# A change to a kernel

A Trainium2 kernel in raw Bass. Each change is traced through the code before it is run; then its result is given, and at the end why.

## The inputs

From the reference program:

~~~python
kernel_name = 'mk_adj_preln_d2_adj_r2_0d8f07'
~~~

The reference program's inputs, by name, type and shape:

~~~text
x: float32 [64, 128, 512]
adj: int32 [64, 128, 128]
L0_gnn_weight: float32 [512, 512]
L0_gnn_wq: float32 [512, 512]
L0_gnn_wk: float32 [512, 512]
L1_gnn_Wq: float32 [512, 512]
L1_gnn_bq: float32 [512]
L1_gnn_Wk: float32 [512, 512]
L1_gnn_bk: float32 [512]
L1_gnn_Wv: float32 [512, 512]
L1_gnn_bv: float32 [512]
L1_gnn_Wo: float32 [512, 512]
L1_gnn_bo: float32 [512]
~~~

## The kernel

This version passes the check below. Parts that the changes do not touch are left out, as marked.

~~~python
from contextlib import ExitStack
import concourse.bass as bass
from concourse import mybir
F32 = mybir.dt.float32
F32R = mybir.dt.float32r
I32 = mybir.dt.int32
ALU = mybir.AluOpType
ACT = mybir.ActivationFunctionType
AXIS = mybir.AxisListType
P = 128
D = 512
C = D // P
HEADS = 16
DH = D // HEADS
HC = P // DH
PAIR = 2
UNITS = C * PAIR
SLOTS = 4
SCALE = float(DH) ** -0.5
EPS = 1e-5
BIG = 1e38
def graph_layers_kernel(nc, x, xT, adj, adjT, w0, wq0T, wk0T, wq1, bq1, wk1, bk1, wv1, bv1, wo1, bo1, out):
    graphs = x.shape[0]
    pairs = graphs // PAIR
# ... lines 25 to 27 left out
    out_pairs = out.rearrange("(g b) n d -> g n b d", b=PAIR)
    norm_rows = nc.dram_tensor("norm_rows", [2, PAIR, P], F32)
    ctx = ExitStack()
    with ctx:
        def sb(name, shape, dtype=F32):
            return ctx.enter_context(nc.sbuf_tensor(name, shape, dtype))
        def sem(name):
            return ctx.enter_context(nc.semaphore(name))
        def parts(name):
            return sb(name + "_hi", [P, C, D], F32R), sb(name + "_lo", [P, C, D], F32R)
# ... lines 38 to 41 left out
        v_hi, v_lo = parts("wv")
        o_hi, o_lo = parts("wo")
        bq = sb("bq", [P, C])
        bk = sb("bk", [P, C])
        bv = sb("bv", [P, C])
# ... lines 47 to 49 left out
        xs = sb("xs", [P, 2, PAIR, D])
# ... lines 51 to 69 left out
        hT1_hi = sb("hT1_hi", [P, C, PAIR, P], F32R)
        hT1_lo = sb("hT1_lo", [P, C, PAIR, P], F32R)
# ... lines 72 to 84 left out
        attT_hi = sb("attT_hi", [P, C, PAIR, P], F32R)
        attT_lo = sb("attT_lo", [P, C, PAIR, P], F32R)
        banks = ctx.enter_context(nc.psum_tensor("banks", [P, 8, D], F32))
        tr_bank = [7, 7, 4, 7, 0, 3, 6, 7]
        qk_bank = [1, 3, 6, 7]
        pv_bank = [4, 5]
        x0_bank, x1_bank, t_bank = [1, 2], [1, 2], [7, 6]
        hw_bank, v_bank, o_bank = [5, 6], [4, 5], [5, 6]
        alpha_bank = 6
        m_bank = [0, 3, 4, 5]
        last_o_bank = [1, 2]
        last_pv_bank = [5, 6]
        w0_in = [sem(f"w0_in{c}") for c in range(C)]
        wraw_in = [sem(f"wraw_in{i}") for i in range(5)]
        bias_in = sem("bias_in")
        zeros_ready = sem("zeros_ready")
        ident_zero = sem("ident_zero")
        ident_ready = sem("ident_ready")
# ... lines 103 to 109 left out
        stored = sem("stored")
# ... lines 111 to 142 left out
        bo_added = sem("bo_added")
# ... lines 144 to 146 left out
        v_done = sem("v_done")
        v_ready = sem("v_ready")
        qk_done = sem("qk_done")
        qk_ready = sem("qk_ready")
# ... lines 151 to 157 left out
        probsT_ready = sem("probsT_ready")
        pv_done = sem("pv_done")
        att_hi_ready = sem("att_hi_ready")
        att_split = sem("att_split")
        o_done = sem("o_done")
        y_ready = sem("y_ready")
        xn0 = xT_sb[:].rearrange("p c b n -> p (c b n)").rearrange("p (b d) -> p b d", b=PAIR)
        def wait(eng, semaphore, g, per_pair, more):
            value = g * per_pair + more
            if not isinstance(value, int) or value > 0:
                eng.wait_ge(semaphore, value)
        wq0T_sb = probs[:, 0:SLOTS].rearrange("p s h k -> p s (h k)")
        wk0T_sb = probs[:, SLOTS:UNITS].rearrange("p s h k -> p s (h k)")
        stage = [wq0T_sb, wk0T_sb, xs[:].rearrange("p a b d -> p (a b) d")]
        split_into = [(w_hi, w_lo), (q_hi, q_lo), (k_hi, k_lo), (v_hi, v_lo), (o_hi, o_lo)]
        W0, WQ, WK, WV, WO = range(5)
        staged = [[stage[2]], [xn1[:], v[:]], [stage[0]], [stage[1]], [stage[0]]]
        def over_pairs(eng, step):
            step(0, 0, False, True, True)
            with eng.Fori(1, pairs - 4, 2) as g:
                step(g, 1, True, True, True)
                step(g + 1, 0, True, True, True)
            step(pairs - 3, 1, True, True, True)
            step(pairs - 2, 0, True, True, False)
            step(pairs - 1, 1, True, False, False)
        def over_pairs_alike(eng, step):
            step(0, False, True, True)
            with eng.Fori(1, pairs - 2, 1) as g:
                step(g, True, True, True)
            step(pairs - 2, True, True, False)
            step(pairs - 1, True, False, False)
        block = ctx.enter_context(nc.Block())
        @block.sync
        def _(sp):
            def load_weight(i, w):
                rows = w.rearrange("(c p) o -> p c o", p=P)
                if len(staged[i]) == 1:
                    sp.dma_start(staged[i][0], rows).then_inc(wraw_in[i], 16)
                else:
                    sp.dma_start(staged[i][0], rows[:, 0:2]).then_inc(wraw_in[i], 16)
                    sp.dma_start(staged[i][1], rows[:, 2:4]).then_inc(wraw_in[i], 16)
# ... lines 199 to 207 left out
            def load_adj(n):
                wait(sp, mask_ready, n, 1, 0)
                sp.wait_ge(x_in, 16)
                sp.dma_start(adj_sb[:], adj_pairs[n]).then_inc(adj_in, 16)
                sp.dma_start(adjT_sb[:], adjT_pairs[n]).then_inc(adj_in, 16)
            def load_x(n, parity):
                wait(sp, x1_ready, n, 2, -2)
                sp.wait_ge(x_in, 16)
                sp.dma_start(x_in_sb[:, parity], x_pairs[n]).then_inc(x_in, 16)
            def load_xT(n):
                wait(sp, hT0_ready, n, 1, 0)
                sp.wait_ge(x_in, 16)
                sp.dma_start(xT_sb[:], xT[n]).then_inc(xT_in, 16)
            def write_norm(n):
                wait(sp, ln_rstd[0], n, 1, 1)
                sp.wait_ge(x_in, 16)
                sp.dma_start(norm_rows[0].rearrange("b n -> n b"), mean_var[:, 0, :, 0],
                             allow_slow_non_contiguous=True).then_inc(row_out, 16)
                sp.dma_start(norm_rows[1].rearrange("b n -> n b"), rstd[:, 0],
                             allow_slow_non_contiguous=True).then_inc(row_out, 16)
            def read_norm(n):
                wait(sp, row_out, n, 32, -32)
                sp.wait_ge(x_in, 16)
                sp.dma_start(norm_row[:].rearrange("p w b n -> p (w b n)"),
                             norm_rows.rearrange("(a w) b n -> a (w b n)", a=1).to_broadcast([P, 2 * PAIR * P])
                             ).then_inc(row_in, 16)
            def store(g, parity):
                wait(sp, y_ready, g, 2, 2)
                sp.wait_ge(x_in, 16)
                sp.dma_start(out_pairs[g], xs[:, parity]).then_inc(stored, 16)
            sp.wait_ge(x_in, 16)
            sp.dma_start(x_in_sb[:, 1], x_pairs[1]).then_inc(x_in, 16)
# ... lines 240 to 245 left out
            def step(g, parity, prev, more, more2):
                if more2:
                    load_x(g + 2, parity)
                    load_xT(g + 2)
                    load_adj(g + 2)
                    write_norm(g + 2)
                if prev:
                    store(g - 1, 1 - parity)
                if more2:
                    read_norm(g + 2)
            over_pairs(sp, step)
            for b in range(PAIR):
                sp.wait_ge(y_ready, 2 * (pairs - 1) + b + 1)
                sp.dma_start(out_pairs[pairs - 1][:, b], xs[:, (pairs - 1) % 2, b]).then_inc(stored, 16)
            sp.wait_ge(stored, 16 * (pairs + 1))
        @block.gpsimd
        def _(pool):
            pool.memset(ident[:], 0.0).then_inc(ident_zero, 1)
            pool.wait_ge(ident_zero, 1)
            pool.affine_select(out=ident[:], in_=ident[:], compare_op=ALU.not_equal, fill=1.0, base=0,
                               pattern=[[-1, P]], channel_multiplier=1).then_inc(ident_ready, 1)
            pool.memset(minus_half[:], -0.5).then_inc(exponent_ready, 1)
            pool.wait_ge(exponent_ready, 1)
            def inverse_root(n, which):
                wait(pool, ln_var[which], n, 1, 1)
                pool.tensor_tensor(rstd[:, which], var_eps[:, which], minus_half[:],
                                   ALU.pow).then_inc(ln_rstd[which], 1)
            def add_bo(n, parity, prev, ahead):
                wait(pool, xn1_ready, n, 2, 2)
                if ahead:
                    wait(pool, hT0_split, n, 1, 2)
                elif prev:
                    wait(pool, probs_ready, n, UNITS, 0)
                pool.tensor_tensor(xs[:, parity], xs[:, parity],
                                   bo[:].rearrange("p (a d) -> p a d", a=1).to_broadcast([P, PAIR, D]),
                                   ALU.add).then_inc(bo_added, 1)
            def centre(n):
                wait(pool, xT_in, n, 16, -16)
                wait(pool, row_in, n, 16, -16)
                pool.tensor_tensor(xT_sb[:].rearrange("p c b n -> p c (b n)"),
                                   xT_sb[:].rearrange("p c b n -> p c (b n)"),
                                   norm_row[:, 0:1].rearrange("p w b n -> p w (b n)").to_broadcast([P, C, PAIR * P]),
                                   ALU.subtract).then_inc(xT_centred, 1)
            inverse_root(0, 0)
            inverse_root(1, 0)
            inverse_root(0, 1)
            pool.wait_ge(bias_in, 16 * 4)
            add_bo(0, 0, False, False)
            def step(g, parity, prev, more, more2):
                if more2:
                    inverse_root(g + 2, 0)
                    centre(g + 2)
                if more:
                    inverse_root(g + 1, 1)
                if more:
                    add_bo(g + 1, 1 - parity, prev, more2)
            over_pairs(pool, step)
        @block.scalar
        def _(act):
# ... lines 305 to 308 left out
            act.dma_start(bv[:], bv1.rearrange("(c p) -> p c", p=P),
                          allow_slow_non_contiguous=True).then_inc(bias_in, 16)
            act.dma_start(bo[:], bo1.rearrange("(a d) -> a d", a=1).to_broadcast([P, D])).then_inc(bias_in, 16)
            def split_hi_weight(i):
                act.wait_ge(wraw_in[i], 16 * len(staged[i]))
                for k, raw in enumerate(staged[i]):
                    part = C // len(staged[i])
                    last = nc.scalar.activation(split_into[i][0][:, k * part:(k + 1) * part], raw, ACT.Copy)
                last.then_inc(split_hi, 1)
            def m_row(r):
                act.wait_ge(m_done, r + 1)
                nc.scalar.activation(m_hi[:, r], banks[:, m_bank[r]], ACT.Copy).then_inc(m_hi_ready, 1)
            def relu_h0(n):
                for k in range(2):
                    wait(act, t0_done, n, 2, k + 1)
                    last = nc.scalar.activation(hT0[:, 2 * k:2 * k + 2].rearrange("p c b n -> p (c b n)"),
                                                banks[:, x0_bank[k]], ACT.Relu)
                last.then_inc(hT0_ready, 1)
            def hi_h0(n):
                wait(act, hT0_ready, n, 1, 1)
                wait(act, hw_done, n, 2, 0)
                nc.scalar.activation(hT0_hi[:], hT0[:], ACT.Copy).then_inc(hT0_hi_ready, 1)
            def copy_t(n, k):
                wait(act, t_done, n, 2, k + 1)
                nc.scalar.activation(tT[:, 2 * k:2 * k + 2].rearrange("p c b n -> p (c b n)"),
                                     banks[:, t_bank[k]], ACT.Copy).then_inc(tT_ready, 1)
            def exp_alpha(n):
                wait(act, alpha_max, n, 1, 1)
                for b in range(PAIR):
                    last = nc.scalar.activation(alphaT[:, b], alphaT[:, b], ACT.Exp,
                                                bias=alpha_nmax[:, b:b + 1],
                                                accum_out=alpha_sum[:, b:b + 1])
                last.then_inc(alpha_exp, 1)
            def scale_hw(n, b):
                wait(act, alpha_ready, n, 1, 1)
                wait(act, hw_done, n, 2, b + 1)
                nc.scalar.activation(hw[:, b], banks[:, hw_bank[b]], ACT.Copy,
                                     scale=alpha_rsum[:, b:b + 1]).then_inc(hw_ready, 1)
            def relu_h1(n):
                for k in range(2):
                    wait(act, t1_done, n, 2, k + 1)
                    nc.scalar.activation(hT1_hi[:, 2 * k:2 * k + 2].rearrange("p c b n -> p (c b n)"),
                                         banks[:, x1_bank[k]], ACT.Relu).then_inc(hT1_hi_ready, 1)
            def copy_v(g, b, nth):
                wait(act, v_done, g, 2, nth + 1)
                nc.scalar.activation(v[:, b], banks[:, v_bank[b]], ACT.Copy).then_inc(v_ready, 1)
            def place_qk(g, c):
                wait(act, qk_done, g, 4, c + 1)
                nc.scalar.activation(qT[:, c].rearrange("p b n -> p (b n)"), banks[:, qk_bank[c], 0:PAIR * P],
                                     ACT.Identity, bias=bq[:, c:c + 1])
                nc.scalar.activation(kT[:, c].rearrange("p b n -> p (b n)"), banks[:, qk_bank[c], PAIR * P:],
                                     ACT.Identity, bias=bk[:, c:c + 1]).then_inc(qk_ready, 1)
            def exp_scores(g, u):
                wait(act, max_ready, g, UNITS, u + 1)
                for j in range(HC):
                    last = nc.scalar.activation(probs[:, u, j], probs[:, u, j], ACT.Exp,
                                                bias=nmax[:, u, j:j + 1], accum_out=sums[:, u, j:j + 1])
                last.then_inc(exp_ready, 1)
            def copy_probsT(g, u):
                wait(act, tr_done, g, UNITS, u + 1)
                nc.scalar.activation(probs[:, u].rearrange("p h q -> p (h q)"), banks[:, tr_bank[u]],
                                     ACT.Copy).then_inc(probsT_ready, 1)
            def att_hi(g, half):
                wait(act, pv_done, g, 2, half + 1)
                for c in (2 * half, 2 * half + 1):
                    cols = slice(c % 2 * PAIR * P, (c % 2 + 1) * PAIR * P)
                    last = nc.scalar.activation(attT_hi[:, c].rearrange("p b n -> p (b n)"),
                                                banks[:, pv_bank[half], cols], ACT.Identity, bias=bv[:, c:c + 1])
                last.then_inc(att_hi_ready, 1)
            relu_h0(0)
            for r in range(C):
# ... lines 380 to 393 left out
            copy_t(1, 1)
            act.wait_ge(bias_in, 16 * 4)
            place_qk(0, 0)
            place_qk(0, 1)
            place_qk(0, 2)
            def step(g, prev, more, more2):
                n = g + 1
                if prev and more:
                    copy_t(n, 0)
                if prev:
                    att_hi(g - 1, 0)
                    att_hi(g - 1, 1)
                exp_scores(g, 0)
                if prev and more:
                    copy_t(n, 1)
                exp_scores(g, 1)
                place_qk(g, 3)
                exp_scores(g, 2)
                copy_probsT(g, 0)
                exp_scores(g, 3)
                if more:
                    exp_alpha(n)
                if not prev:
                    scale_hw(n, 0)
                    scale_hw(n, 1)
                copy_probsT(g, 1)
                if not prev:
                    copy_probsT(g, 2)
                exp_scores(g, 4)
                if prev and more:
                    scale_hw(n, 0)
                if prev and more:
                    scale_hw(n, 1)
                if prev:
                    copy_probsT(g, 2)
                copy_probsT(g, 3)
                if not more:
                    copy_v(g, 1, 0)
                exp_scores(g, 5)
                if more:
                    copy_v(g, 0, 0)
                exp_scores(g, 6)
                if more:
                    copy_v(g, 1, 1)
                    relu_h1(n)
                if prev:
                    exp_scores(g, 7)
                if not more:
                    copy_v(g, 0, 1)
                copy_probsT(g, 4)
                copy_probsT(g, 5)
                copy_probsT(g, 6)
                if not prev:
                    exp_scores(g, 7)
                if not more:
                    att_hi(g, 0)
                if more:
                    place_qk(n, 0)
                if more2:
                    hi_h0(n + 1)
                if more:
                    place_qk(n, 1)
                copy_probsT(g, 7)
                if more:
                    place_qk(n, 2)
            over_pairs_alike(act, step)
            for c in (2, 3):
                act.wait_ge(pv_done, 2 * (pairs - 1) + c)
                nc.scalar.activation(attT_hi[:, c].rearrange("p b n -> p (b n)"),
                                     banks[:, last_pv_bank[c - 2], 0:PAIR * P], ACT.Identity,
                                     bias=bv[:, c:c + 1]).then_inc(att_hi_ready, 1)
        @block.vector
        def _(dve):
            def graph_stats(which, n, rows, b):
                if which == 1:
                    wait(dve, x1_ready, n, 2, b + 1)
                nc.vector.bn_stats(stats[:, which, b], rows[:, b]).then_inc(ln_stats[which], 1)
            def mean_var_eps(which, n):
                wait(dve, ln_stats[which], n, 2, 2)
                dve.sem_inc(stats_seen, 1)
                for b in range(PAIR):
                    nc.vector.bn_aggr(mean_var[:, which, b], stats[:, which, b]).then_inc(ln_aggr[which], 1)
                wait(dve, ln_aggr[which], n, 2, 2)
                nc.vector.tensor_scalar(var_eps[:, which].rearrange("p (b a) -> p b a", a=1),
                                        mean_var[:, which, :, 1:2], EPS, None, ALU.add).then_inc(ln_var[which], 1)
            def norm_apply(which, n, rows, xn):
                wait(dve, ln_rstd[which], n, 1, 1)
                for b in range(PAIR):
                    nc.vector.tensor_scalar(xn[:, b], rows[:, b], mean_var[:, which, b, 0:1],
                                            rstd[:, which, b:b + 1],
                                            ALU.subtract, ALU.mult).then_inc([xn0_ready, xn1_ready][which], 1)
            def norm0_stats(n, parity):
                wait(dve, x_in, n, 16, 16)
                graph_stats(0, n, x_in_sb[:, parity], 0)
                graph_stats(0, n, x_in_sb[:, parity], 1)
                mean_var_eps(0, n)
            def masks(n, parity):
                wait(dve, adj_in, n, 32, 32)
                nc.vector.tensor_scalar(edge[:], adj_sb[:], 0.0, None, ALU.not_equal).then_inc(edge_ready, 1)
                wait(dve, edge_ready, n, 1, 1)
                nc.vector.tensor_reduce(has_edge[:], edge[:], AXIS.X, ALU.max).then_inc(edge_any, 1)
                wait(dve, edge_any, n, 1, 1)
                nc.vector.reciprocal(has_edge_r[:], has_edge[:]).then_inc(edge_rec, 1)
                wait(dve, edge_rec, n, 1, 1)
                nc.vector.scalar_tensor_tensor(low[:], has_edge_r[:], -BIG, has_edge[:], ALU.mult,
                                               ALU.mult).then_inc(low_ready, 1)
                wait(dve, low_ready, n, 1, 1)
                for b in range(PAIR):
                    nc.vector.tensor_scalar(mask_add[:, parity, b], adj_sb[:, b], 0.0, low[:, b:b + 1],
                                            ALU.is_equal, ALU.mult)
                nc.vector.tensor_scalar(edgeT[:], adjT_sb[:], 0.0, None, ALU.not_equal).then_inc(mask_ready, 1)
            def split_h0(n):
                wait(dve, hT0_ready, n, 1, 1)
                nc.vector.tensor_copy(hT0_hi[:], hT0[:]).then_inc(hT0_hi_ready, 1)
                lo_h0(n)
            def scale_h0(n):
                wait(dve, xT_centred, n, 1, -1)
                wait(dve, alpha_done, n, 1, 0)
                nc.vector.scalar_tensor_tensor(
                    hT0[:].rearrange("p c b n -> p c (b n)"), xT_sb[:].rearrange("p c b n -> p c (b n)"), 0.0,
                    norm_row[:, 1:2].rearrange("p w b n -> p w (b n)").to_broadcast([P, C, PAIR * P]),
                    ALU.max, ALU.mult).then_inc(hT0_ready, 1)
            def lo_h0(n):
                wait(dve, hT0_hi_ready, n, 1, 1)
                nc.vector.tensor_tensor(hT0_lo[:], hT0[:], hT0_hi[:].bitcast(F32),
                                        ALU.subtract).then_inc(hT0_split, 1)
            def mask_alpha(n):
                wait(dve, mask_ready, n, 1, 1)
                wait(dve, alpha_done, n, 1, 1)
                nc.vector.scalar_tensor_tensor(alphaT[:].rearrange("p b n -> p (b n)"),
                                               banks[:, alpha_bank, 0:PAIR * P], 0.0,
                                               edgeT[:].rearrange("p b n -> p (b n)"),
                                               ALU.max, ALU.mult).then_inc(alpha_masked, 1)
                wait(dve, alpha_masked, n, 1, 1)
                nc.vector.tensor_reduce(alpha_nmax[:], alphaT[:], AXIS.X, ALU.max,
                                        negate=True).then_inc(alpha_max, 1)
            def alpha_sums(n):
                wait(dve, alpha_exp, n, 1, 1)
                nc.vector.reciprocal(alpha_rsum[:], alpha_sum[:]).then_inc(alpha_ready, 1)
            def residual0(n, parity, b):
                wait(dve, ao_done, n, 2, b + 1)
                wait(dve, stored, n, 16, -16)
                nc.vector.tensor_tensor(xs[:, parity, b], x_in_sb[:, parity, b], banks[:, hw_bank[b]],
                                        ALU.add).then_inc(x1_ready, 1)
            def lo_h1(n, k):
                wait(dve, hT1_hi_ready, n, 2, k + 1)
                nc.vector.scalar_tensor_tensor(
                    hT1_lo[:, 2 * k:2 * k + 2].rearrange("p c b n -> p (c b n)"), banks[:, x1_bank[k]], 0.0,
                    hT1_hi[:, 2 * k:2 * k + 2].rearrange("p c b n -> p (c b n)").bitcast(F32),
                    ALU.max, ALU.subtract).then_inc(hT1_split, 1)
            def mask_scores(g, parity, u):
                i = u % SLOTS
                b = u % PAIR
                wait(dve, score_done, g, 2, u // SLOTS + 1)
                wait(dve, pv_done, g, 2, u // SLOTS - 1)
                mask_b = mask_add[:, parity, b:b + 1].to_broadcast([P, HC, P])
                nc.vector.scalar_tensor_tensor(probs[:, u], banks[:, 0:HC, i * P:(i + 1) * P],
                                               SCALE, mask_b, ALU.mult, ALU.add).then_inc(score_masked, 1)
            def row_max(g, u):
                wait(dve, score_masked, g, UNITS, u + 1)
                nc.vector.tensor_reduce(nmax[:, u], probs[:, u], AXIS.X, ALU.max,
                                        negate=True).then_inc(max_ready, 1)
            def normalise(g, u):
                wait(dve, exp_ready, g, UNITS, u + 1)
                nc.vector.reciprocal(rsums[:, u], sums[:, u]).then_inc(rsum_ready, 1)
                wait(dve, rsum_ready, g, UNITS, u + 1)
                nc.vector.tensor_tensor(probs[:, u], probs[:, u],
                                        rsums[:, u].rearrange("p (h a) -> p h a", a=1).to_broadcast([P, HC, P]),
                                        ALU.mult).then_inc(probs_ready, 1)
            def att_lo(g, half):
                wait(dve, att_hi_ready, g, 2, half + 1)
                for c in (2 * half, 2 * half + 1):
                    cols = slice(c % 2 * PAIR * P, (c % 2 + 1) * PAIR * P)
                    last = nc.vector.scalar_tensor_tensor(attT_lo[:, c].rearrange("p b n -> p (b n)"),
                                                          banks[:, pv_bank[half], cols], bv[:, c:c + 1],
                                                          attT_hi[:, c].rearrange("p b n -> p (b n)").bitcast(F32),
                                                          ALU.add, ALU.subtract)
                last.then_inc(att_split, 1)
            def residual1(g, parity, b, bank_of):
                wait(dve, bo_added, g, 1, 1)
                wait(dve, o_done, g, 2, b + 1)
                nc.vector.tensor_tensor(xs[:, parity, b], xs[:, parity, b], banks[:, bank_of[b]],
                                        ALU.add).then_inc(y_ready, 1)
            def split_lo_weight(i):
                hi, lo = split_into[i]
# ... lines 579 to 583 left out
            def m_row(r):
                dve.wait_ge(m_hi_ready, r + 1)
                nc.vector.tensor_tensor(m_lo[:, r], banks[:, m_bank[r]], m_hi[:, r].bitcast(F32),
                                        ALU.subtract).then_inc(m_ready, 1)
            nc.vector.memset(hw[:, 0], 0.0).then_inc(zeros_ready, 1)
            norm0_stats(0, 0)
            norm_apply(0, 0, x_in_sb[:, 0], xn0)
# ... lines 591 to 617 left out
            def step(g, parity, prev, more, more2):
# ... lines 619 to 639 left out
                row_max(g, 3)
                normalise(g, 1)
                if not prev:
                    normalise(g, 2)
                    normalise(g, 3)
                if prev:
                    residual1(g - 1, 1 - parity, 0, o_bank)
                if prev and more:
                    mask_alpha(n)
                mask_scores(g, parity, 4)
                if prev:
                    normalise(g, 2)
                if not prev:
                    alpha_sums(n)
                row_max(g, 4)
# ... lines 655 to 677 left out
                else:
# ... lines 679 to 683 left out
                    if more:
                        residual0(n, 1 - parity, 1)
                        graph_stats(1, n, xs[:, 1 - parity], 0)
                        graph_stats(1, n, xs[:, 1 - parity], 1)
                        mean_var_eps(1, n)
                    row_max(g, 7)
                    if not more:
                        residual1(g - 1, 1 - parity, 1, o_bank)
                    if more:
                        norm_apply(1, n, xs[:, 1 - parity], xn1)
                    normalise(g, 5)
                    normalise(g, 6)
                    if more:
                        lo_h1(n, 0)
                        lo_h1(n, 1)
                normalise(g, 7)
                if more2:
                    scale_h0(n + 1)
                    lo_h0(n + 1)
                if not more:
                    att_lo(g, 0)
            over_pairs(dve, step)
            for c in (2, 3):
                dve.wait_ge(att_hi_ready, 2 * (pairs - 1) + c)
                nc.vector.scalar_tensor_tensor(attT_lo[:, c].rearrange("p b n -> p (b n)"),
                                               banks[:, last_pv_bank[c - 2], 0:PAIR * P], bv[:, c:c + 1],
                                               attT_hi[:, c].rearrange("p b n -> p (b n)").bitcast(F32),
                                               ALU.add, ALU.subtract).then_inc(att_split, 1)
            residual1(pairs - 1, (pairs - 1) % 2, 0, last_o_bank)
            residual1(pairs - 1, (pairs - 1) % 2, 1, last_o_bank)
        @block.tensor
        def _(pe):
            def by_rows(bank_out, hi, lo, b, weight_hi, weight_lo, first=0, end=C):
                for c in range(first, end):
                    nc.tensor.matmul(bank_out, hi[:, c, b], weight_hi[:, c], start=(c == 0), stop=False)
                    nc.tensor.matmul(bank_out, hi[:, c, b], weight_lo[:, c], start=False, stop=False)
                    last = nc.tensor.matmul(bank_out, lo[:, c, b], weight_hi[:, c], start=False,
                                            stop=(c == C - 1))
                return last
            def by_columns(region, weight_hi, weight_lo, cols, hi, lo, before=None):
                for c in range(C):
                    if before is not None:
                        before(c)
                    h_hi = hi[:, c].rearrange("p b n -> p (b n)")
                    h_lo = lo[:, c].rearrange("p b n -> p (b n)")
                    nc.tensor.matmul(region, weight_hi[:, c, cols], h_hi, start=(c == 0), stop=False)
                    nc.tensor.matmul(region, weight_hi[:, c, cols], h_lo, start=False, stop=False)
                    last = nc.tensor.matmul(region, weight_lo[:, c, cols], h_hi, start=False,
                                            stop=(c == C - 1))
                return last
            def chunk(c):
                return slice(c * P, c * P + P)
            def transpose_x(two_banks, xn, done, b):
# ... lines 737 to 742 left out
            def transpose_x0(n):
                for b in range(PAIR):
                    wait(pe, xn0_ready, n, 2, b + 1)
                    transpose_x(x0_bank, xn0, t0_done, b)
            def project_t(n, k, at_start=False, halves=(0, 1)):
                def m_row_split(r):
                    if at_start:
                        pe.wait_ge(m_ready, r + 1)
                wait(pe, hT0_split, n, 1, 1)
                if k == 0 and not at_start:
                    wait(pe, probsT_ready, n, UNITS, -UNITS)
                elif not at_start:
                    wait(pe, qk_ready, n, 4, -1)
                elif k == 1 and n == 1:
                    wait(pe, x1_ready, n, 2, 0)
# ... lines 758 to 770 left out
            def project_hw(n, b):
                wait(pe, y_ready, n, 2, b - 3)
                if b == 1:
                    wait(pe, alpha_masked, n, 1, 1)
                by_rows(banks[:, hw_bank[b]], hT0_hi, hT0_lo, b, w_hi, w_lo).then_inc(hw_done, 1)
            def alpha_hw(n, b):
                wait(pe, hw_ready, n, 2, b + 1)
                nc.tensor.matmul(banks[:, hw_bank[b]], alphaT[:, b], hw[:, b], start=True,
                                 stop=True).then_inc(ao_done, 1)
            def transpose_x1(n):
                wait(pe, score_masked, n, UNITS, 0)
                for b in range(PAIR):
                    wait(pe, xn1_ready, n, 2, b + 1)
                    transpose_x(x1_bank, xn1, t1_done, b)
            def project_q(g, c):
                def input_split(i):
                    if c == 0 and i % 2 == 0:
                        wait(pe, hT1_split, g, 2, i // 2 + 1)
                if c == 1:
                    wait(pe, probsT_ready, g, UNITS, -2)
                if c == 2:
                    wait(pe, probsT_ready, g, UNITS, -1)
                by_columns(banks[:, qk_bank[c], 0:PAIR * P], q_hi, q_lo, chunk(c), hT1_hi, hT1_lo, input_split)
            def project_k(g, c):
                by_columns(banks[:, qk_bank[c], PAIR * P:], k_hi, k_lo, chunk(c), hT1_hi, hT1_lo).then_inc(qk_done, 1)
            def project_v(g, b, more):
                if b == 0:
                    wait(pe, probsT_ready, g, UNITS, 3)
                elif more:
                    wait(pe, x1_ready, g, 2, 3)
                else:
                    wait(pe, y_ready, g, 2, -1)
                by_rows(banks[:, v_bank[b]], hT1_hi, hT1_lo, b, v_hi, v_lo).then_inc(v_done, 1)
            def scores(g, half, more):
                wait(pe, qk_ready, g, 4, 2 * half + 2)
                if half == 0:
                    wait(pe, probsT_ready, g, UNITS, -3)
                else:
                    wait(pe, score_masked, g, UNITS, SLOTS)
                for i in range(2):
                    c = 2 * half + i
                    for b in range(PAIR):
                        for j in range(HC):
                            rows = slice(DH * j, DH * j + DH)
                            last = nc.tensor.matmul(banks[:, j, chunk(i * PAIR + b)], qT[rows, c, b], kT[rows, c, b],
                                                    start=True, stop=True)
                last.then_inc(score_done, 1)
            def transpose_probs(g, u, more):
                wait(pe, probs_ready, g, UNITS, u + 1)
                if u == 0:
                    wait(pe, qk_ready, g, 4, 4)
                if u in (1, 3):
                    wait(pe, probsT_ready, g, UNITS, (u + 1) // 2)
                if u == 2:
                    wait(pe, att_split, g, 2, -1)
                if u in (4, 5):
                    wait(pe, score_masked, g, UNITS, UNITS)
                if u == 6 and more:
                    wait(pe, x1_ready, g, 2, 4)
                elif u == 6:
                    wait(pe, y_ready, g, 2, 0)
                if u == 7:
                    wait(pe, probsT_ready, g, UNITS, 4)
                for j in range(HC):
                    last = nc.tensor.transpose(banks[:, tr_bank[u], chunk(j)], probs[:, u, j], ident[:])
                last.then_inc(tr_done, 1)
            def probs_v(g, half):
                wait(pe, probsT_ready, g, UNITS, half * SLOTS + SLOTS)
                wait(pe, v_ready, g, 2, 2)
                for i in range(2):
                    for b in range(PAIR):
                        for j in range(HC):
                            head = (2 * half + i) * HC + j
                            last = nc.tensor.matmul(banks[DH * j:DH * (j + 1), pv_bank[half], chunk(i * PAIR + b)],
                                                    v[:, b, head * DH:(head + 1) * DH],
                                                    probs[:, half * SLOTS + i * PAIR + b, j], start=True, stop=True)
                last.then_inc(pv_done, 1)
            def project_o(g, b, next_alpha):
                wait(pe, att_split, g, 2, 2)
                if b == 1 and next_alpha:
                    wait(pe, alpha_masked, g, 1, 3)
                elif b == 1:
                    wait(pe, qk_ready, g, 4, min(7, 4 * (pairs - g)))
                by_rows(banks[:, o_bank[b]], attT_hi, attT_lo, b, o_hi, o_lo).then_inc(o_done, 1)
            def last_probs_v(g, c):
                wait(pe, probsT_ready, g, UNITS, c * PAIR + PAIR)
                for b in range(PAIR):
                    for j in range(HC):
                        head = c * HC + j
                        last = nc.tensor.matmul(banks[DH * j:DH * (j + 1), last_pv_bank[c - 2], chunk(b)],
                                                v[:, b, head * DH:(head + 1) * DH],
                                                probs[:, c * PAIR + b, j], start=True, stop=True)
                last.then_inc(pv_done, 1)
            def project_last_o(g, b, first, end):
                wait(pe, score_masked, g, UNITS, UNITS)
                wait(pe, att_split, g, 2, max(1, end - 1))
                last = by_rows(banks[:, last_o_bank[b]], attT_hi, attT_lo, b, o_hi, o_lo, first, end)
                if end == C:
                    last.then_inc(o_done, 1)
            pe.wait_ge(zeros_ready, 1)
            for i in range(2):
                nc.tensor.matmul(banks[:, t_bank[0]], hw[:, 0, 0:P], hw[:, 0], start=True, stop=True)
            for c in range(C):
                if c == C - 1:
# ... lines 875 to 901 left out
            def step(g, prev, more, more2):
                n = g + 1
                scores(g, 0, more)
                if prev:
                    probs_v(g - 1, 0)
                    probs_v(g - 1, 1)
                if prev and more:
                    project_t(n, 0)
                    project_t(n, 1)
                if more:
                    wait(pe, tT_ready, n, 2, 1)
                project_q(g, 3)
                project_k(g, 3)
                if prev:
                    project_o(g - 1, 0, more)
                if not prev:
                    wait(pe, qk_ready, g, 4, 3)
                if more:
                    alpha_product(n)
                if not prev:
                    project_hw(n, 0)
                transpose_probs(g, 0, more)
                scores(g, 1, more)
                if not prev:
                    project_hw(n, 1)
                transpose_probs(g, 1, more)
                if prev and more:
                    project_o(g - 1, 1, more)
                    project_hw(n, 0)
                if not more:
                    project_v(g, 1, more)
                transpose_probs(g, 2, more)
                if prev and more:
                    project_hw(n, 1)
                if more:
                    alpha_hw(n, 0)
                transpose_probs(g, 3, more)
                if more:
                    alpha_hw(n, 1)
                if not prev:
                    pe.wait_ge(split_done, WV + 1)
                if not more:
                    project_o(g - 1, 1, more)
                project_v(g, 0, more)
                if more:
                    project_v(g, 1, more)
                else:
                    transpose_probs(g, 4, more)
                if more:
                    transpose_x1(n)
                if more:
                    transpose_probs(g, 4, more)
                transpose_probs(g, 5, more)
                transpose_probs(g, 6, more)
                if not more:
                    probs_v(g, 0)
                if more:
                    project_q(n, 0)
                    project_k(n, 0)
                    project_q(n, 1)
                    project_k(n, 1)
                transpose_probs(g, 7, more)
                if more:
                    project_q(n, 2)
                    project_k(n, 2)
                if not prev:
                    pe.wait_ge(split_done, WO + 1)
            over_pairs_alike(pe, step)
            last_probs_v(pairs - 1, 2)
            last_probs_v(pairs - 1, 3)
            project_last_o(pairs - 1, 0, 0, 2)
            project_last_o(pairs - 1, 1, 0, 2)
            for b in range(PAIR):
                for c in (2, 3):
                    project_last_o(pairs - 1, b, c, c + 1)
_INS = ["x", "adj", "L0_gnn_weight", "L0_gnn_wq", "L0_gnn_wk", "L1_gnn_Wq", "L1_gnn_bq", "L1_gnn_Wk",
        "L1_gnn_bk", "L1_gnn_Wv", "L1_gnn_bv", "L1_gnn_Wo", "L1_gnn_bo"]
_TRANSPOSED = ["L0_gnn_wq", "L0_gnn_wk"]
def kernel(**inputs):
    import numpy as np
    import concourse.bacc as bacc
# ... lines 983 to 985 left out
    for name in _INS:
        a = np.ascontiguousarray(inputs[name].T if name in _TRANSPOSED else inputs[name])
        arrays[f"in_{name}"] = a
        args.append(nc.dram_tensor(f"in_{name}", a.shape, mybir.dt.from_np(a.dtype), kind="ExternalInput").ap())
        if name == "x":
            xT = np.ascontiguousarray(a.reshape(-1, PAIR, P, C, P).transpose(0, 4, 3, 1, 2))
            arrays["in_xT"] = xT
            args.append(nc.dram_tensor("in_xT", xT.shape, mybir.dt.from_np(xT.dtype), kind="ExternalInput").ap())
        if name == "adj":
            aT = np.ascontiguousarray(a.transpose(0, 2, 1))
            arrays["in_adjT"] = aT
            args.append(nc.dram_tensor("in_adjT", aT.shape, mybir.dt.from_np(aT.dtype), kind="ExternalInput").ap())
    out = nc.dram_tensor("out_x", arrays["in_x"].shape, F32, kind="ExternalOutput").ap()
# ... lines 999 to 1002 left out
~~~

## The check

Each version is built for the chip and then run in the instruction-level simulator with its race detector on. The run must end, and the outputs must be finite and agree with the reference within bounds. A version can fail by a data race, a semaphore race, a deadlock, NaN or inf, wrong values, a read of memory that it has not written, or a refusal by the build. The simulator fills memory that was never written with NaN and refuses most reads of bytes that still belong to an earlier tile.

## Change 1, to the kernel above

~~~diff
--- before.py
+++ after.py
@@ -92,8 +92,9 @@
         hw_bank, v_bank, o_bank = [5, 6], [4, 5], [5, 6]
         alpha_bank = 6
         m_bank = [0, 3, 4, 5]
-        last_o_bank = [1, 2]
-        last_pv_bank = [5, 6]
+        last_step_o_bank, last_v_bank = [6, 5], [4, 6]
+        last_pv_bank = [4, 0, 5, 6]
+        last_o = [(0, slice(0, D), 1), (1, slice(0, D // 2), 2), (1, slice(D // 2, D), 3)]
         w0_in = [sem(f"w0_in{c}") for c in range(C)]
         wraw_in = [sem(f"wraw_in{i}") for i in range(5)]
         bias_in = sem("bias_in")
@@ -254,10 +255,10 @@
                 if more2:
                     read_norm(g + 2)
             over_pairs(sp, step)
-            for b in range(PAIR):
-                sp.wait_ge(y_ready, 2 * (pairs - 1) + b + 1)
-                sp.dma_start(out_pairs[pairs - 1][:, b], xs[:, (pairs - 1) % 2, b]).then_inc(stored, 16)
-            sp.wait_ge(stored, 16 * (pairs + 1))
+            for i, (b, cols, _) in enumerate(last_o):
+                sp.wait_ge(y_ready, 2 * (pairs - 1) + i + 1)
+                sp.dma_start(out_pairs[pairs - 1][:, b, cols], xs[:, (pairs - 1) % 2, b, cols]).then_inc(stored, 16)
+            sp.wait_ge(stored, 16 * (pairs + 2))
         @block.gpsimd
         def _(pool):
             pool.memset(ident[:], 0.0).then_inc(ident_zero, 1)
@@ -349,9 +350,9 @@
                     wait(act, t1_done, n, 2, k + 1)
                     nc.scalar.activation(hT1_hi[:, 2 * k:2 * k + 2].rearrange("p c b n -> p (c b n)"),
                                          banks[:, x1_bank[k]], ACT.Relu).then_inc(hT1_hi_ready, 1)
-            def copy_v(g, b, nth):
+            def copy_v(g, b, nth, bank_of):
                 wait(act, v_done, g, 2, nth + 1)
-                nc.scalar.activation(v[:, b], banks[:, v_bank[b]], ACT.Copy).then_inc(v_ready, 1)
+                nc.scalar.activation(v[:, b], banks[:, bank_of[b]], ACT.Copy).then_inc(v_ready, 1)
             def place_qk(g, c):
                 wait(act, qk_done, g, 4, c + 1)
                 nc.scalar.activation(qT[:, c].rearrange("p b n -> p (b n)"), banks[:, qk_bank[c], 0:PAIR * P],
@@ -428,25 +429,23 @@
                     copy_probsT(g, 2)
                 copy_probsT(g, 3)
                 if not more:
-                    copy_v(g, 1, 0)
+                    copy_v(g, 1, 0, last_v_bank)
                 exp_scores(g, 5)
                 if more:
-                    copy_v(g, 0, 0)
+                    copy_v(g, 0, 0, v_bank)
                 exp_scores(g, 6)
                 if more:
-                    copy_v(g, 1, 1)
+                    copy_v(g, 1, 1, v_bank)
                     relu_h1(n)
                 if prev:
                     exp_scores(g, 7)
                 if not more:
-                    copy_v(g, 0, 1)
+                    copy_v(g, 0, 1, last_v_bank)
                 copy_probsT(g, 4)
                 copy_probsT(g, 5)
                 copy_probsT(g, 6)
                 if not prev:
                     exp_scores(g, 7)
-                if not more:
-                    att_hi(g, 0)
                 if more:
                     place_qk(n, 0)
                 if more2:
@@ -457,10 +456,10 @@
                 if more:
                     place_qk(n, 2)
             over_pairs_alike(act, step)
-            for c in (2, 3):
-                act.wait_ge(pv_done, 2 * (pairs - 1) + c)
+            for c in range(C):
+                act.wait_ge(pv_done, 2 * (pairs - 1) + c + 1)
                 nc.scalar.activation(attT_hi[:, c].rearrange("p b n -> p (b n)"),
-                                     banks[:, last_pv_bank[c - 2], 0:PAIR * P], ACT.Identity,
+                                     banks[:, last_pv_bank[c], 0:PAIR * P], ACT.Identity,
                                      bias=bv[:, c:c + 1]).then_inc(att_hi_ready, 1)
         @block.vector
         def _(dve):
@@ -643,7 +642,7 @@
                     normalise(g, 2)
                     normalise(g, 3)
                 if prev:
-                    residual1(g - 1, 1 - parity, 0, o_bank)
+                    residual1(g - 1, 1 - parity, 0, o_bank if more else last_step_o_bank)
                 if prev and more:
                     mask_alpha(n)
                 mask_scores(g, parity, 4)
@@ -688,7 +687,7 @@
                         mean_var_eps(1, n)
                     row_max(g, 7)
                     if not more:
-                        residual1(g - 1, 1 - parity, 1, o_bank)
+                        residual1(g - 1, 1 - parity, 1, last_step_o_bank)
                     if more:
                         norm_apply(1, n, xs[:, 1 - parity], xn1)
                     normalise(g, 5)
@@ -700,24 +699,27 @@
                 if more2:
                     scale_h0(n + 1)
                     lo_h0(n + 1)
-                if not more:
-                    att_lo(g, 0)
             over_pairs(dve, step)
-            for c in (2, 3):
-                dve.wait_ge(att_hi_ready, 2 * (pairs - 1) + c)
+            for c in range(C):
+                dve.wait_ge(att_hi_ready, 2 * (pairs - 1) + c + 1)
                 nc.vector.scalar_tensor_tensor(attT_lo[:, c].rearrange("p b n -> p (b n)"),
-                                               banks[:, last_pv_bank[c - 2], 0:PAIR * P], bv[:, c:c + 1],
+                                               banks[:, last_pv_bank[c], 0:PAIR * P], bv[:, c:c + 1],
                                                attT_hi[:, c].rearrange("p b n -> p (b n)").bitcast(F32),
                                                ALU.add, ALU.subtract).then_inc(att_split, 1)
-            residual1(pairs - 1, (pairs - 1) % 2, 0, last_o_bank)
-            residual1(pairs - 1, (pairs - 1) % 2, 1, last_o_bank)
+            dve.wait_ge(bo_added, pairs)
+            for i, (b, cols, bank) in enumerate(last_o):
+                dve.wait_ge(o_done, 2 * (pairs - 1) + i + 1)
+                y = xs[:, (pairs - 1) % 2, b, cols]
+                nc.vector.tensor_tensor(y, y, banks[:, bank, cols], ALU.add).then_inc(y_ready, 1)
         @block.tensor
         def _(pe):
-            def by_rows(bank_out, hi, lo, b, weight_hi, weight_lo, first=0, end=C):
+            def by_rows(bank_out, hi, lo, b, weight_hi, weight_lo, first=0, end=C, before=None, cols=slice(0, D)):
                 for c in range(first, end):
-                    nc.tensor.matmul(bank_out, hi[:, c, b], weight_hi[:, c], start=(c == 0), stop=False)
-                    nc.tensor.matmul(bank_out, hi[:, c, b], weight_lo[:, c], start=False, stop=False)
-                    last = nc.tensor.matmul(bank_out, lo[:, c, b], weight_hi[:, c], start=False,
+                    if before is not None:
+                        before(c)
+                    nc.tensor.matmul(bank_out, hi[:, c, b], weight_hi[:, c, cols], start=(c == 0), stop=False)
+                    nc.tensor.matmul(bank_out, hi[:, c, b], weight_lo[:, c, cols], start=False, stop=False)
+                    last = nc.tensor.matmul(bank_out, lo[:, c, b], weight_hi[:, c, cols], start=False,
                                             stop=(c == C - 1))
                 return last
             def by_columns(region, weight_hi, weight_lo, cols, hi, lo, before=None):
@@ -800,7 +802,7 @@
                     wait(pe, x1_ready, g, 2, 3)
                 else:
                     wait(pe, y_ready, g, 2, -1)
-                by_rows(banks[:, v_bank[b]], hT1_hi, hT1_lo, b, v_hi, v_lo).then_inc(v_done, 1)
+                by_rows(banks[:, (v_bank if more else last_v_bank)[b]], hT1_hi, hT1_lo, b, v_hi, v_lo).then_inc(v_done, 1)
             def scores(g, half, more):
                 wait(pe, qk_ready, g, 4, 2 * half + 2)
                 if half == 0:
@@ -828,7 +830,7 @@
                 if u == 6 and more:
                     wait(pe, x1_ready, g, 2, 4)
                 elif u == 6:
-                    wait(pe, y_ready, g, 2, 0)
+                    wait(pe, v_ready, g, 2, 1)
                 if u == 7:
                     wait(pe, probsT_ready, g, UNITS, 4)
                 for j in range(HC):
@@ -845,27 +847,38 @@
                                                     v[:, b, head * DH:(head + 1) * DH],
                                                     probs[:, half * SLOTS + i * PAIR + b, j], start=True, stop=True)
                 last.then_inc(pv_done, 1)
-            def project_o(g, b, next_alpha):
+            def project_o(g, b):
                 wait(pe, att_split, g, 2, 2)
-                if b == 1 and next_alpha:
+                if b == 1:
                     wait(pe, alpha_masked, g, 1, 3)
-                elif b == 1:
-                    wait(pe, qk_ready, g, 4, min(7, 4 * (pairs - g)))
                 by_rows(banks[:, o_bank[b]], attT_hi, attT_lo, b, o_hi, o_lo).then_inc(o_done, 1)
+            def project_last_step_o(g, b):
+                def att_half_split(c):
+                    if c % 2 == 0:
+                        wait(pe, att_split, g, 2, c // 2 + 1 if b == 0 else 2)
+                if b == 0:
+                    wait(pe, qk_ready, pairs - 1, 4, 3)
+                by_rows(banks[:, last_step_o_bank[b]], attT_hi, attT_lo, b, o_hi, o_lo,
+                        before=att_half_split).then_inc(o_done, 1)
             def last_probs_v(g, c):
-                wait(pe, probsT_ready, g, UNITS, c * PAIR + PAIR)
+                wait(pe, probsT_ready, g, UNITS, [2, 5, 6, 8][c])
+                wait(pe, v_ready, g, 2, 2)
+                if c == 2:
+                    wait(pe, y_ready, g, 2, 0)
                 for b in range(PAIR):
                     for j in range(HC):
                         head = c * HC + j
-                        last = nc.tensor.matmul(banks[DH * j:DH * (j + 1), last_pv_bank[c - 2], chunk(b)],
+                        last = nc.tensor.matmul(banks[DH * j:DH * (j + 1), last_pv_bank[c], chunk(b)],
                                                 v[:, b, head * DH:(head + 1) * DH],
                                                 probs[:, c * PAIR + b, j], start=True, stop=True)
                 last.then_inc(pv_done, 1)
-            def project_last_o(g, b, first, end):
+            def project_last_o(g, piece, c):
+                b, cols, bank = last_o[piece]
                 wait(pe, score_masked, g, UNITS, UNITS)
-                wait(pe, att_split, g, 2, max(1, end - 1))
-                last = by_rows(banks[:, last_o_bank[b]], attT_hi, attT_lo, b, o_hi, o_lo, first, end)
-                if end == C:
+                wait(pe, probsT_ready, g, UNITS, 6)
+                wait(pe, att_split, g, 2, c + 1)
+                last = by_rows(banks[:, bank, cols], attT_hi, attT_lo, b, o_hi, o_lo, c, c + 1, cols=cols)
+                if c == C - 1:
                     last.then_inc(o_done, 1)
             pe.wait_ge(zeros_ready, 1)
             for i in range(2):
@@ -912,8 +925,10 @@
                     wait(pe, tT_ready, n, 2, 1)
                 project_q(g, 3)
                 project_k(g, 3)
-                if prev:
-                    project_o(g - 1, 0, more)
+                if prev and more:
+                    project_o(g - 1, 0)
+                elif prev:
+                    project_last_step_o(g - 1, 0)
                 if not prev:
                     wait(pe, qk_ready, g, 4, 3)
                 if more:
@@ -926,7 +941,7 @@
                     project_hw(n, 1)
                 transpose_probs(g, 1, more)
                 if prev and more:
-                    project_o(g - 1, 1, more)
+                    project_o(g - 1, 1)
                     project_hw(n, 0)
                 if not more:
                     project_v(g, 1, more)
@@ -941,7 +956,7 @@
                 if not prev:
                     pe.wait_ge(split_done, WV + 1)
                 if not more:
-                    project_o(g - 1, 1, more)
+                    project_last_step_o(g - 1, 1)
                 project_v(g, 0, more)
                 if more:
                     project_v(g, 1, more)
@@ -953,8 +968,6 @@
                     transpose_probs(g, 4, more)
                 transpose_probs(g, 5, more)
                 transpose_probs(g, 6, more)
-                if not more:
-                    probs_v(g, 0)
                 if more:
                     project_q(n, 0)
                     project_k(n, 0)
@@ -967,13 +980,14 @@
                 if not prev:
                     pe.wait_ge(split_done, WO + 1)
             over_pairs_alike(pe, step)
-            last_probs_v(pairs - 1, 2)
-            last_probs_v(pairs - 1, 3)
-            project_last_o(pairs - 1, 0, 0, 2)
-            project_last_o(pairs - 1, 1, 0, 2)
-            for b in range(PAIR):
+            for c in range(C):
+                last_probs_v(pairs - 1, c)
+            for c in (0, 1):
+                for piece in range(3):
+                    project_last_o(pairs - 1, piece, c)
+            for piece in range(3):
                 for c in (2, 3):
-                    project_last_o(pairs - 1, b, c, c + 1)
+                    project_last_o(pairs - 1, piece, c)
 _INS = ["x", "adj", "L0_gnn_weight", "L0_gnn_wq", "L0_gnn_wk", "L1_gnn_Wq", "L1_gnn_bq", "L1_gnn_Wk",
         "L1_gnn_bk", "L1_gnn_Wv", "L1_gnn_bv", "L1_gnn_Wo", "L1_gnn_bo"]
 _TRANSPOSED = ["L0_gnn_wq", "L0_gnn_wk"]
~~~

### Trace

1. Diff in order, with g = pairs-1 =: G.
- Tables: `last_step_o_bank` [6,5], `last_v_bank` [4,6], `last_pv_bank` [4,0,5,6], and `last_o`, three pieces on banks 1, 2, 3.
- Sync tail: three stores instead of two, and `stored` wait at 16*(pairs+2).
- ACT: `copy_v` takes a bank table; `att_hi(g, 0)` is dropped; the tail loops c = 0..3.
- DVE: `residual1(g-1, ...)` uses `last_step_o_bank` in the last step; `att_lo(g, 0)` is dropped; the tail has four att pieces and three y pieces.
- PE: `by_rows` gains `before` and `cols`; `project_v` changes banks; transpose 6 waits on `v_ready`; `project_last_step_o`, `last_probs_v` and `project_last_o` are new or rewritten; `probs_v(g, 0)` is dropped; the tail order changes.

2. Who frees bank 6 before `project_last_step_o(G-1, 0)`? Its last occupant is `project_q/k(n, 2)` of step G-1 (`qk_bank[2]` = 6), read by `place_qk(G, 2)`. That is the third place_qk of pair G, so `qk_ready` = 4G+3. The line `wait(pe, qk_ready, pairs - 1, 4, 3)` asks exactly 4G+3. `project_t` and `alpha_product`, which also use bank 6, run only with `more`. The old code reached the same number: min(7, 8) from 4(G-1) gives 4G+3.

3. Inputs of that projection: `att_half_split` waits at c = 0 for 2(G-1)+1 and at c = 2 for 2(G-1)+2. `att_lo` half 0 writes chunks 0 and 1, and half 1 writes 2 and 3. The hi parts precede each lo part through `att_hi_ready`. The att_lo calls of the step body lie in left-out lines; the counts above are what the printed waits of `transpose_probs` (2G-1) also use.

4. Does `project_v(G, 1)` write bank 6 while pair G-1's residual reads it? `wait(pe, y_ready, g, 2, -1)` gives 2G-1 = 2(G-1)+1, the increment of `residual1(g-1, ..., 0, ...)`, which now reads `banks[:, 6]`. No collision follows.

5. `project_last_step_o(G-1, 1)` writes bank 5. Bank 5 held probs_v(G-1, 1), read by ACT att_hi and DVE att_lo half 1. With b = 1 the wait is att_split 2(G-1)+2 at c = 0, before the first matmul. In the passing order project_v(g,1) used bank 5 there; now it does not, so nothing sits between. Closed.

6. `project_v(G, 0)` writes bank 4, held by transpose 2. `wait(pe, probsT_ready, g, UNITS, 3)` covers copy_probsT(G, 2). Transpose 2 itself waits att_split 2G-1, so pair G-1's att half 0 has left bank 4.

7. Transpose 6 writes bank 6, now holding v row block 1. ACT issues `copy_v(g, 1, 0, last_v_bank)` first, giving v_ready 2G+1, and the wait is `wait(pe, v_ready, g, 2, 1)` = 2G+1. The dropped y_ready 2G guarded o(1), which now lives in bank 5, not 6. Bank 6's earlier residual reader was passed in step 4.

8. `last_probs_v`, one c at a time.
- c = 0, bank 4: v_ready 2G+2 means copy_v(G, 0, 1) has read bank 4; probsT 8G+2 gives units 0 and 1.
- c = 1, bank 0: probsT 8G+5 covers units 2 and 3 and copy_probsT(G, 4), the reader of bank 0. Transpose 4 had waited for all score_masked.
- c = 2, bank 5: probsT 8G+6 gives units 4 and 5; `wait(pe, y_ready, g, 2, 0)` = 2G is residual1(G-1, 1), the reader of bank 5.
- c = 3, bank 6: probsT 8G+8 covers units 6 and 7 and copy_probsT(G, 6), the reader of bank 6.

Every matmul has start and stop. The Trainium skill's PSUM page says first_mm clears only bits over the bank and the quadrants written, not data. The b = 0 columns therefore survive b = 1's start, and j selects separate quadrants.

9. ACT tail: `pv_done` stood at 2G after pair G-1, and four increments give 2G+1..2G+4; c waits 2G+c+1. It overwrites attT_hi[:, c], last read by both project_last_step_o calls. Those stand before last_probs_v in the PE stream, and the TensorE page states that matmuls complete in program order, so pv_done implies those reads ended. DVE writes attT_lo only after att_hi_ready 2G+c+1, which inherits that order. ACT and DVE read the same bank in sequence, and banks 4, 0, 5, 6 differ between c values, so PE filling c+1 does not collide.

10. `project_last_o` banks: piece 0 on bank 1, piece 1 on bank 2, piece 2 on bank 3. score_masked 8G+8 frees all score banks. Bank 3 also held transpose 5, and `wait(pe, probsT_ready, g, UNITS, 6)` covers its copy. att_split counts 2G+1..2G+4, with c waiting 2G+c+1. Could a start clear another open group? Each piece owns a bank, so the interleaving over pieces for c = 0, 1 is safe. Output widths are 512, 256 and 256, matching weight `cols`; hi and lo index the same columns. Keyword and positional order in `by_rows(..., c, c + 1, cols=cols)` fits the signature.

11. y tail: o_done is 2G before it, then pieces complete in order 0, 1, 2 at c = 3: 2G+1..2G+3. DVE waits 2G+i+1 and reads a finished bank while PE writes another. `dve.wait_ge(bo_added, pairs)`: add_bo runs once at n = 0 and for n = 1..pairs-1, total pairs. One PSUM input per tensor_tensor, fp32 to SBUF, is legal. y_ready becomes 2G+1..2G+3, matching sync's waits, and xs column ranges of the three pieces are disjoint.

12. `stored`: store(g-1) runs for g = 1..G, so pairs-1 stores; plus three is pairs+2, times 16. The wait demands the full total, so no partial mix of increments can meet it.

13. Deadlock question. PE project_v(G, 1) needs residual1(G-1, 0), which needs o_done 2G-1, issued earlier on PE. On DVE that residual stands after normalise(g, 1), whose exp_scores(G, 1) is early on ACT and needs the first scores half. Transpose 6 needs copy_v(G, 1, 0), which needs v_done 2G+1 issued before transpose 2. residual1(G-1, 1) needs o_done 2G, issued before project_v(G, 0). copy_v(G, 0, 1) follows exp_scores(7), whose row_max(7) stands before that residual on DVE. The tail removal of att_hi and att_lo took probs_v(g, 0) with it, so no count is orphaned. Part of the DVE step is left out; its printed ends do not form a cycle.

14. Remaining: `last_o_bank` has no printed user left, and all printed copy_v and project_o calls carry the new arguments. Left-out lines cannot be judged.

15. Weighing: no fault found. The riskiest new access is bank 5 reused by last_probs_v c = 2 after the pair G-1 residual, closed by `wait(pe, y_ready, g, 2, 0)`; next is bank 3 for piece 2, closed by the probsT wait of 6. The forecast is a pass.

Verdict before the run: it passes the check (chance of passing: 90 in 100).

### Result

The version passed the check. It also gave the right result on a Trainium2 chip.

## Why change 1 passed

A near version failed with a data race:

~~~text
PsumBankConflict: PSUM bank conflict (core 0): DVE READ(banks) and the earlier Activation READ(banks) both use PSUM bank 4, partitions 0-31, and nothing orders them: the earlier instruction is Activation instruction #2030 and engine DVE is only synchronized with Activation instructions through #2029.
Prior Instruction I-806 : ACT Activation wait:S[pv_done]>=63 out=[dt.float32r@attT_hi_set+256:[[1024, 128], [1, 256]]] in=[dt.float32@banks_set+2304:[[4096, 128], [1, 256]], dt.float32@bv_set+1:[[4, 128], [1, 1]], 1, 0] func=ActivationFunctionType.Identity  update:S[att_hi_ready]++1
[cut]
~~~

From that version to this one (the hunks that bear on the fault; one other is left out):

~~~diff
--- before.py
+++ after.py
@@ -94,6 +94,6 @@
         m_bank = [0, 3, 4, 5]
         last_step_o_bank, last_v_bank = [6, 5], [4, 6]
-        last_o_bank = [1, 2]
-        last_pv_bank = [5, 6]
+        last_pv_bank = [4, 0, 5, 6]
+        last_o = [(0, slice(0, D), 1), (1, slice(0, D // 2), 2), (1, slice(D // 2, D), 3)]
         w0_in = [sem(f"w0_in{c}") for c in range(C)]
         wraw_in = [sem(f"wraw_in{i}") for i in range(5)]
@@ -174,10 +174,4 @@
         W0, WQ, WK, WV, WO = range(5)
         staged = [[stage[2]], [xn1[:], v[:]], [stage[0]], [stage[1]], [stage[0]]]
-        def last_att(c):
-            if c < 2:
-                return banks[:, pv_bank[0], c * PAIR * P:(c + 1) * PAIR * P]
-            return banks[:, last_pv_bank[c - 2], 0:PAIR * P]
-        def half_cols(i):
-            return slice(i * D // 2, (i + 1) * D // 2)
         def over_pairs(eng, step):
             step(0, 0, False, True, True)
@@ -467,6 +458,7 @@
             over_pairs_alike(act, step)
             for c in range(C):
-                act.wait_ge(pv_done, 2 * (pairs - 1) + max(1, c))
-                nc.scalar.activation(attT_hi[:, c].rearrange("p b n -> p (b n)"), last_att(c), ACT.Identity,
+                act.wait_ge(pv_done, 2 * (pairs - 1) + c + 1)
+                nc.scalar.activation(attT_hi[:, c].rearrange("p b n -> p (b n)"),
+                                     banks[:, last_pv_bank[c], 0:PAIR * P], ACT.Identity,
                                      bias=bv[:, c:c + 1]).then_inc(att_hi_ready, 1)
         @block.vector
@@ -711,13 +703,13 @@
             for c in range(C):
                 dve.wait_ge(att_hi_ready, 2 * (pairs - 1) + c + 1)
-                nc.vector.scalar_tensor_tensor(attT_lo[:, c].rearrange("p b n -> p (b n)"), last_att(c),
-                                               bv[:, c:c + 1],
+                nc.vector.scalar_tensor_tensor(attT_lo[:, c].rearrange("p b n -> p (b n)"),
+                                               banks[:, last_pv_bank[c], 0:PAIR * P], bv[:, c:c + 1],
                                                attT_hi[:, c].rearrange("p b n -> p (b n)").bitcast(F32),
                                                ALU.add, ALU.subtract).then_inc(att_split, 1)
-            residual1(pairs - 1, (pairs - 1) % 2, 0, last_o_bank)
-            for i in range(2):
-                dve.wait_ge(o_done, 2 * (pairs - 1) + i + 2)
-                y = xs[:, (pairs - 1) % 2, 1, half_cols(i)]
-                nc.vector.tensor_tensor(y, y, banks[:, last_o_bank[1], half_cols(i)], ALU.add).then_inc(y_ready, 1)
+            dve.wait_ge(bo_added, pairs)
+            for i, (b, cols, bank) in enumerate(last_o):
+                dve.wait_ge(o_done, 2 * (pairs - 1) + i + 1)
+                y = xs[:, (pairs - 1) % 2, b, cols]
+                nc.vector.tensor_tensor(y, y, banks[:, bank, cols], ALU.add).then_inc(y_ready, 1)
         @block.tensor
         def _(pe):
@@ -870,17 +862,21 @@
                         before=att_half_split).then_inc(o_done, 1)
             def last_probs_v(g, c):
-                wait(pe, probsT_ready, g, UNITS, c * PAIR + PAIR)
-                wait(pe, y_ready, g, 2, 0)
+                wait(pe, probsT_ready, g, UNITS, [2, 5, 6, 8][c])
+                wait(pe, v_ready, g, 2, 2)
+                if c == 2:
+                    wait(pe, y_ready, g, 2, 0)
                 for b in range(PAIR):
                     for j in range(HC):
                         head = c * HC + j
-                        last = nc.tensor.matmul(banks[DH * j:DH * (j + 1), last_pv_bank[c - 2], chunk(b)],
+                        last = nc.tensor.matmul(banks[DH * j:DH * (j + 1), last_pv_bank[c], chunk(b)],
                                                 v[:, b, head * DH:(head + 1) * DH],
                                                 probs[:, c * PAIR + b, j], start=True, stop=True)
                 last.then_inc(pv_done, 1)
-            def project_last_o(g, b, c, cols=slice(0, D)):
+            def project_last_o(g, piece, c):
+                b, cols, bank = last_o[piece]
                 wait(pe, score_masked, g, UNITS, UNITS)
+                wait(pe, probsT_ready, g, UNITS, 6)
                 wait(pe, att_split, g, 2, c + 1)
-                last = by_rows(banks[:, last_o_bank[b], cols], attT_hi, attT_lo, b, o_hi, o_lo, c, c + 1, cols=cols)
+                last = by_rows(banks[:, bank, cols], attT_hi, attT_lo, b, o_hi, o_lo, c, c + 1, cols=cols)
                 if c == C - 1:
                     last.then_inc(o_done, 1)
@@ -979,6 +975,4 @@
                     project_k(n, 1)
                 transpose_probs(g, 7, more)
-                if not more:
-                    probs_v(g, 0)
                 if more:
                     project_q(n, 2)
@@ -987,14 +981,12 @@
                     pe.wait_ge(split_done, WO + 1)
             over_pairs_alike(pe, step)
-            last_probs_v(pairs - 1, 2)
-            last_probs_v(pairs - 1, 3)
+            for c in range(C):
+                last_probs_v(pairs - 1, c)
             for c in (0, 1):
-                for b in range(PAIR):
-                    project_last_o(pairs - 1, b, c)
-            for c in (2, 3):
-                project_last_o(pairs - 1, 0, c)
-            for i in range(2):
+                for piece in range(3):
+                    project_last_o(pairs - 1, piece, c)
+            for piece in range(3):
                 for c in (2, 3):
-                    project_last_o(pairs - 1, 1, c, half_cols(i))
+                    project_last_o(pairs - 1, piece, c)
 _INS = ["x", "adj", "L0_gnn_weight", "L0_gnn_wq", "L0_gnn_wk", "L1_gnn_Wq", "L1_gnn_bq", "L1_gnn_Wk",
         "L1_gnn_bk", "L1_gnn_Wv", "L1_gnn_bv", "L1_gnn_Wo", "L1_gnn_bo"]
~~~

The near version broke in the tail, where ACT runs the four `attT_hi` pieces while DVE follows at least one piece behind. DVE piece c waits only for `att_hi_ready` at 2G+c+1 (G = pairs - 1), so ACT may already be reading piece c+1. That is safe only if the two pieces lie in different banks. `last_pv_bank = [4, 0, 5, 6]` ensures this.

The near version put c = 0 and c = 1 together: `last_att` returned `pv_bank[0]`, bank 4, for `c < 2`. Its message names the ACT read at offset 2304 = 4*512 + 256 with bias `bv+1`, which is piece 1. Its `pv_done>=63` gives 2G = 62, so 32 pairs. DVE was synchronised only through #2029, likely piece 0, so the DVE access is likely the piece 0 read; its own line is cut.

The PSUM page states the rule: two engines on one bank and quadrant collide, reads against reads included, whatever the columns.

The starting kernel also kept two chunks in one bank, but `att_hi` incremented once, after both, so `att_lo` ran after both ACT reads.

The new banks are free when PE writes them: `[2, 5, 6, 8][c]`, `v_ready` at 2G+2 and, for bank 5, `y_ready` at 2G.

The trace in hindsight. The forecast was right. Step 9 decided it with "banks 4, 0, 5, 6 differ between c values", but it drew only the PE consequence and the same-piece sequence; it did not name DVE piece c against ACT piece c+1, the overlap behind the near failure. Step 15 ranked bank 5 riskiest.

Step 3 is false in one place: "the counts above are what the printed waits of transpose_probs (2G-1) also use". The counts are 2G-1 and 2G; `transpose_probs` uses only 2G-1.

Steps 3 and 13 rested partly on left-out DVE lines; the pass settles those doubts for the simulated run, and the chip's right result is separate evidence. The other recounted numbers hold.

To carry over. When one increment per pair of chunks is split into one per chunk, check that the engine following behind never reads the PSUM bank and quadrant that the leading engine is reading for the next chunk; disjoint columns do not help.
